# A change to a kernel

A Trainium2 kernel in raw Bass. Each change is traced through the code before it is run; then its result is given, and at the end why.

## The inputs

From the reference program:

~~~python
kernel_name = 'mk_macaron_d1_jaxref_r8_eb19ef'
_drawn_inputs = setup_inputs
def setup_inputs(seed: int=0):
    np.random.seed(seed)
    _w = jnp.asarray
    def _L0_attn_setup():
        import jax, jax.numpy as jnp
        import numpy as np
        B, T, C, H = (4, 256, 128, 16)
        D = C // H
        SCALE = float(np.sqrt(C / H))
        key = jax.random.key(seed)
        ks = jax.random.split(key, 6)
        s = 0.02
        return {'X': jax.random.normal(ks[0], (B, T, C), dtype=jnp.float32), 'Wq': jax.random.normal(ks[1], (C, C), dtype=jnp.float32) * s, 'Wk': jax.random.normal(ks[2], (C, C), dtype=jnp.float32) * s, 'Wv': jax.random.normal(ks[3], (C, C), dtype=jnp.float32) * s, 'Wo': jax.random.normal(ks[4], (C, C), dtype=jnp.float32) * s, 'bo': jax.random.normal(ks[5], (C,), dtype=jnp.float32) * s}
    _L0_attn_in = _L0_attn_setup()
    def _L0_ffn_setup():
        import jax, jax.numpy as jnp
        import numpy as np
        BLOCK = 16
        _GRID = jnp.array([0.0, 0.5, 1.0, 1.5, 2.0, 3.0, 4.0, 6.0], dtype=jnp.float32)
        _MID = jnp.array([0.25, 0.75, 1.25, 1.75, 2.5, 3.5, 5.0], dtype=jnp.float32)
        def fp4_quant_dequant(x):
            shape = x.shape
            xb = x.reshape(shape[:-1] + (shape[-1] // BLOCK, BLOCK))
            scale = jnp.max(jnp.abs(xb), axis=-1, keepdims=True) / 6.0
            scale = jnp.maximum(scale, jnp.float32(1e-12))
            xn = xb / scale
            idx = jnp.searchsorted(_MID, jnp.abs(xn))
            q = _GRID[idx] * jnp.sign(xn) * scale
            return q.reshape(shape)
        def fp4_linear(x, w):
            xq = fp4_quant_dequant(x)
            wq = fp4_quant_dequant(w)
            return jnp.einsum('bsk,nk->bsn', xq, wq)
        key = jax.random.key(seed)
        k1, k2, k3, k4 = jax.random.split(key, 4)
        H, I = (128, 352)
        x = jax.random.normal(k1, (4, 512, H), dtype=jnp.float32)
        w_gate = jax.random.normal(k2, (I, H), dtype=jnp.float32) * 0.02
        w_up = jax.random.normal(k3, (I, H), dtype=jnp.float32) * 0.02
        w_down = jax.random.normal(k4, (H, I), dtype=jnp.float32) * 0.02
        return {'x': x, 'w_gate': w_gate, 'w_up': w_up, 'w_down': w_down}
    _L0_ffn_in = _L0_ffn_setup()
    _d = {'L0_attn_X': _L0_attn_in['X'], 'L0_attn_Wq': _L0_attn_in['Wq'], 'L0_attn_Wk': _L0_attn_in['Wk'], 'L0_attn_Wv': _L0_attn_in['Wv'], 'L0_attn_Wo': _L0_attn_in['Wo'], 'L0_attn_bo': _L0_attn_in['bo'], 'L0_ffn_w_gate': _L0_ffn_in['w_gate'], 'L0_ffn_w_up': _L0_ffn_in['w_up'], 'L0_ffn_w_down': _L0_ffn_in['w_down']}
    _x0 = _d['L0_attn_X']
    _d['L0_attn_X'] = jax.random.normal(jax.random.fold_in(jax.random.key(seed), 1), (16, 256, 128), dtype=_x0.dtype)
    del _x0
    return _d
def setup_inputs(seed=0):
    import zlib
    import numpy as np
    out = dict(_drawn_inputs(seed))
    spreads = {}
    factors = {'L0_attn_Wq': 8.0,
     'L0_attn_Wk': 8.0,
     'L0_attn_Wv': 7.223,
     'L0_attn_Wo': 7.073,
     'L0_ffn_w_gate': 5.66,
     'L0_ffn_w_up': 5.501,
     'L0_ffn_w_down': 5.522}
    for name, (base, spread) in spreads.items():
        noise = np.random.default_rng([zlib.crc32(name.encode()), seed]).standard_normal(out[name].shape)
        drawn = base * np.exp(spread * noise) if base else spread * noise
        out[name] = jnp.asarray(drawn.astype(out[name].dtype))
    for name, factor in factors.items():
        out[name] = (out[name] * factor).astype(out[name].dtype)
    return out
~~~

## The kernel

This version passes the check below. Parts that the changes do not touch are left out, as marked.

~~~python
from contextlib import ExitStack
import numpy as np
import concourse.bass as bass
from concourse import mybir
F32 = mybir.dt.float32
BF16 = mybir.dt.bfloat16
I16 = mybir.dt.int16
ALU = mybir.AluOpType
ACT = mybir.ActivationFunctionType
AX_X = mybir.AxisListType.X
P = 128
T = 256
NT = T // P
H = 16
D = 8
BLOCK = 16
HG = 4
GROUPS = H // HG
CHUNKS = 3 * GROUPS
PARTS = 3
QROWS = PARTS * PARTS * D
SROWS = QROWS + PARTS
VW = 32
EPS = 1e-5
NEG = -1.0e30
SCALE_MIN = 1e-12
BELOW_ONE = float(np.float32(1.0) - np.float32(2.0) ** -24)
# ... lines 28 to 42 stand in the diff
    "lnN xT bias stack qk split",
    "v",
    "S0 S1 S2 S3 S4 S5 S6 S7",
    "S8 S9 S10 S11 nmS nm ST0",
    "ST1 ST2 ST3 ST4 ST5 AV0 ST6 ST7 AV1 ST8 ST9 ST10 ST11 AV2",
    "AV3 oT0 oT1 yT",
    "wo",
)) for step in steps.split()}
ATT_ORDER = """
ST1 ST2 S8 lnN AV3 S9 v S10 ST3 xT wo S11 nmS ST4 ST5 AV0 ST6 oT0 ST7 bias nm stack S0 qk AV1
split S1 S2 ST8 ST9 lnS S3 oT1 ST10 lnA S4 lnE ST11 S5 yT ST0 S6 AV2 S7
""".split()
ATT_UNROLL = 4
PART_TURNS = 2
# ... lines 57 to 59 left out
assert sorted(FFN_ORDER) == sorted(FFN_LAG) and sorted(ATT_ORDER) == sorted(ATT_LAG)
ATT_BANK = {"xT": "at0", "qk": "at0", "v": "at1", "nm": "at1", "oT0": "at0", "oT1": "at1", "yT": "at1", "wo": "at1"}
# ... lines 62 to 64 left out
SERIES = {k: (k, 0, 1) for k in ("xT", "qk", "v", "nm", "yT", "wo")}
# ... lines 66 to 72 left out
def bank_user_before(step, it, batches):
# ... lines 74 to 77 left out
    if not isinstance(it, int):
# ... lines 79 to 85 left out
def first(b, n):
    return isinstance(b, int) and b < n
def wait_apart(eng, semaphore, n, passed):
    eng.wait_ge(semaphore, n)
    if not isinstance(n, int):
        eng.sem_inc(passed, 1)
class Pipeline:
    def __init__(self, order, lag, unroll, batches, steps):
        self.order, self.lag, self.unroll, self.batches, self.steps = order, lag, unroll, batches, steps
        depth = max(lag.values())
# ... lines 96 to 98 left out
    def iteration(self, it, turn):
        for name in self.order:
            b = it - self.lag[name]
            if name in self.steps and not (isinstance(it, int) and not 0 <= b < self.batches):
                self.steps[name](b, (turn - self.lag[name]) % self.unroll, it)
    def peeled(self, its):
        for it in its:
# ... lines 106 to 113 left out
    hand_over(ffn1, att, FFN_TO_ATT)
    att.loop(eng)
    hand_over(att, ffn2, ATT_TO_FFN)
    ffn2.loop(eng)
    ffn2.peeled(range(ffn2.end, ffn2.stop))
def hand_over(a, b, mix):
    at = [a.end, 0]
    for n in mix:
        (a, b)[n].peeled([at[n]])
        at[n] += 1
    assert at == [a.stop, b.start]
def macaron_kernel(nc, X, Wq, Wk, Wv, Wo, bo, Wg, Wu, Wd, out):
    NB, _, C = X.shape
    I = Wg.shape[0]
# ... lines 128 to 134 stand in the diff
    x_dram = X.rearrange("b (j p) c -> p b j c", p=P)
    out_dram = out.rearrange("b (j p) c -> p b j c", p=P)
    ctx = ExitStack()
    with ctx:
        def sb(name, shape, dt=F32, home=ctx):
            return home.enter_context(nc.sbuf_tensor(name, shape, dt))
        def sem(name):
            return ctx.enter_context(nc.semaphore(name))
        x_all = sb("x_all", [P, NB, NT, C])
        ident = sb("ident", [P, P])
        ident_bf = sb("ident_bf", [P, P], BF16)
        zeros_bf = sb("zeros_bf", [P, HG, P], BF16)
        causal = sb("causal", [P, HG, P], BF16)
# ... lines 148 to 153 stand in the diff
        wguT = sb("wguT", [P, 2, I])
        wdT = sb("wdT", [P, KT, C])
        class QuantBuffers:
            def __init__(self, n, m, turns, home=ctx):
                self.m, self.blocks = m, m // BLOCK
                self.amax, self.inv = (sb(f"{n}_{k}", [P, m // BLOCK], F32, home) for k in ("amax", "inv"))
                self.scale = sb(f"{n}_scale", [P, turns, m // BLOCK], F32, home)
                self.normed = sb(f"{n}_normed", [P, m], F32, home)
                self.odd, self.exps, self.magic, self.sum = (
                    sb(f"{n}_{k}", [P, m], BF16, home) for k in ("odd", "exps", "magic", "sum"))
                self.grid = sb(f"{n}_grid", [P, turns, m], BF16, home)
                self.out = sb(f"{n}_out", [P, turns, m], F32, home)
# ... lines 166 to 176 stand in the diff
                self.rstd_ready = sem(f"{n}_rstd_ready")
                self.mean_neg_ready = sem(f"{n}_mean_neg_ready")
                self.shift_ready = sem(f"{n}_shift_ready")
                self.out_ready = sem(f"{n}_out_ready")
        wn = 3 * KT * P
        weights_only = ExitStack()
        w_raw, wquant = sb("w_raw", [P, wn], home=weights_only), QuantBuffers("w", wn, 1, weights_only)
        weights_only.close()
        probs = sb("probs", [P, CHUNKS, 512])
        oT = sb("oT", [P, OT_TURNS, GROUPS, T])
        fln = NormBuffers("fln", 2)
        xquant = QuantBuffers("xq", NT * C, 2)
        hquant = QuantBuffers("hq", NT * I, 2)
        f_xT = sb("f_xT", [P, 2, T])
        f_silu = sb("f_silu", [P, NT, I])
        f_h = sb("f_h", [P, NT, I])
        f_hT = sb("f_hT", [P, KT, T])
        aln = NormBuffers("aln", 1)
# ... lines 195 to 212 left out
        class FfnBanks:
            def __init__(self, gate, up, xT, hT, dn):
                self.gate, self.up, self.xT, self.hT, self.dn = gate, up, xT, hT, dn
        ffn1_ps = FfnBanks(gate=(st0, s0), up=(at1, s1), xT=at0, hT=(ot0, ot1), dn=st1)
        ffn2_ps = FfnBanks(gate=(s1, st1), up=(st0, ot0), xT=s0, hT=(ot1, at0), dn=at1)
        X_CHUNKS = [(0, 2), (2, NB)]
        x_loaded = [sem(f"x_loaded{i}") for i in range(len(X_CHUNKS))]
        w_cleared, w_loaded, wa_loaded, bias_loaded = sem("w_cleared"), sem("w_loaded"), sem("wa_loaded"), sem("bias_loaded")
        wqk_ready, consts, ones_ready, ones_stacked = sem("wqk_ready"), sem("consts"), sem("ones_ready"), sem("ones_stacked")
        wT_filled, wT_read = sem("wT_filled"), sem("wT_read")
        f_xT_filled, f_xT_read = sem("f_xT_filled"), sem("f_xT_read")
        gu_filled = [sem(f"gu{j}_filled") for j in range(NT)]
        silu_ready = [sem(f"gu{j}_silu_ready") for j in range(NT)]
        h_ready = [sem(f"gu{j}_h_ready") for j in range(NT)]
        hT_filled = [sem(f"hT{j}_filled") for j in range(NT)]
        hT_read = [sem(f"hT{j}_read") for j in range(NT)]
        dn_filled, x_ready = sem("dn_filled"), sem("x_ready")
        series = sorted({name for name, _, _ in SERIES.values()})
        filled = {k: sem(f"{k}_filled") for k in series}
        taken = {k: sem(f"{k}_taken") for k in series}
        parts1_ready, parts2_ready, parts3_ready = (
# ... lines 234 to 240 stand in the diff
        @block.sync
        def _(sp):
            def load_x(n):
                lo, hi = X_CHUNKS[n]
                sp.dma_start(x_all[:, lo:hi], x_dram[:, lo:hi]).then_inc(x_loaded[n], 16)
            load_x(0)
            raw = w_raw[:, :].rearrange("p (t c) -> p t c", c=P)
            for n, w in ((0, Wg), (KT, Wu)):
                sp.dma_start(raw[:, n:n + KT - 1, :], w[0:(KT - 1) * P, :].rearrange("(t p) c -> p t c", p=P)).then_inc(w_loaded, 16)
                sp.dma_start(raw[0:KLAST, n + KT - 1, :], w[(KT - 1) * P:I, :]).then_inc(w_loaded, 16)
            sp.dma_start(w_raw[:, 2 * KT * P:2 * KT * P + I], Wd).then_inc(w_loaded, 16)
            load_x(1)
            for n, w in enumerate((Wq, Wk, Wv, Wo)):
                sp.dma_start(wqkvo[:, n, :], w).then_inc(wa_loaded, 16)
            for j in range(NT):
                sp.dma_start(bias2[:, j, :], bo.rearrange("(o c) -> o c", o=1).to_broadcast([P, C])).then_inc(bias_loaded, 16)
            sp.wait_ge(ones_ready, 1)
            sp.dma_start(k_stack[QROWS:SROWS, :, :, :].rearrange("p s h t -> p (s h) t"),
                         ones[:, :].unsqueeze(1).to_broadcast([PARTS, ATT_UNROLL * H, T])).then_inc(ones_stacked, 16)
# ... lines 260 to 274 left out
                wait_apart(sp, taken["nm"], b + 1, passed_sp)
                if not first(b, ATT_UNROLL):
                    wait_apart(sp, filled["ST"], CHUNKS * (b - ATT_UNROLL + 1), passed_sp)
                sp.dma_start(q_stack[QROWS:SROWS, s, :, :], nmT[:, s, :]).then_inc(nm_loaded, 16)
            att = Pipeline(ATT_ORDER, ATT_LAG, ATT_UNROLL, NB, {"stack": stack, "nm": load_nm})
            att.peeled(range(att.start))
            att.loop(sp)
            att.peeled(range(att.end, att.stop))
            with sp.Fori(0, NB, 1) as b:
                wait_apart(sp, x_ready, b + NB + 1, passed_sp)
                sp.dma_start(out_dram[:, b, :, :], x_all[:, b, :, :]).then_inc(stored, 16)
            sp.wait_ge(stored, 16 * NB)
        @block.gpsimd
        def _(pool):
# ... lines 289 to 298 stand in the diff
                                    base=0, pattern=[[-1, P]], channel_multiplier=1).then_inc(consts, 1)
            nc.gpsimd.affine_select(out=causal[:, :, :], in_=zeros_bf[:, :, :], compare_op=ALU.is_ge, fill=NEG,
                                    base=0, pattern=[[0, HG], [-1, P]], channel_multiplier=1).then_inc(consts, 1)
# ... lines 302 to 309 stand in the diff
                nc.gpsimd.tensor_tensor(ln.shift[:, :], ln.mean_neg[:, :], ln.rstd[:, :], ALU.mult).then_inc(ln.shift_ready, 1)
            def rescale(q, n, s):
                pool.wait_ge(q.step, QSTEPS * (n + 1))
                nc.gpsimd.tensor_tensor(
                    q.out[:, s, :].rearrange("p (n k) -> p n k", k=BLOCK), q.grid[:, s, :].rearrange("p (n k) -> p n k", k=BLOCK),
                    q.scale[:, s, :].unsqueeze(2).to_broadcast([P, q.blocks, BLOCK]), ALU.mult).then_inc(q.ready, 1)
            def ffn(base, ps):
                def x_rescale(b, s, it):
# ... lines 318 to 328 stand in the diff
                nc.gpsimd.tensor_tensor(qk_parts[:, s % PART_TURNS, 2, :], qk_rest[:, :], qk_parts[:, s % PART_TURNS, 1, :],
                                        ALU.subtract).then_inc(parts3_ready, 1)
            def bias(b, s, it):
                pool.wait_ge(aln.out_ready, NT * (b + 1))
                nc.gpsimd.tensor_tensor(x_all[:, b, :, :], x_all[:, b, :, :], bias2[:, :, :], ALU.add).then_inc(bias_added, 1)
            def mask(c):
                r = c % 3
                heads, stride = (2, T) if r < 2 else (HG, P)
                def f(b, s, it):
                    wait_apart(pool, taken["ST"], CHUNKS * b + c + 1, passed_pool)
                    v = probs[:, c, :].rearrange("p (h q) -> p h q", q=stride)[:, :, 0:P]
                    nc.gpsimd.affine_select(out=v, in_=v, compare_op=ALU.is_ge, fill=0.0, base=0,
                                            pattern=[[0, heads], [1, P]], channel_multiplier=-1).then_inc(masked, 1)
                return f
            ffn1, ffn2 = ffn(0, ffn1_ps), ffn(NB, ffn2_ps)
# ... lines 344 to 351 left out
            pool_steps = {"lnE": lambda b, s, it: inverse_std(aln, b), "split": third_parts, "bias": bias}
            pool_steps.update({f"ST{c}": mask(c) for c in range(CHUNKS)})
            all_phases(pool, ffn1, Pipeline(ATT_ORDER, ATT_LAG, ATT_UNROLL, NB, pool_steps), ffn2, 1)
        @block.scalar
        def _(act):
            def norm_apply(ln, turn, n, b, out_used):
                act.wait_ge(ln.shift_ready, n + 1)
                if out_used:
                    act.wait_ge(*out_used)
                for j in range(NT):
                    nc.scalar.activation(ln.out[:, turn, C * j:C * j + C], x_all[:, b, j, :], ACT.Identity,
                                         scale=ln.rstd[:, j:j + 1], bias=ln.shift[:, j:j + 1]).then_inc(ln.out_ready, 1)
            def magic(q, n):
# ... lines 365 to 373 stand in the diff
                    act.wait_ge(dn_filled, b + base + 1)
                    nc.scalar.copy(x_all[:, b, :, :].rearrange("p j c -> p (j c)"), ps.dn[:, 0:NT * C]).then_inc(x_ready, 1)
                def x_copy(b, s, it):
                    act.wait_ge(f_xT_filled, b + base + 1)
                    if base or not first(b, 2):
                        act.wait_ge(gu_filled[NT - 1], b + base - 1)
                    nc.scalar.copy(f_xT[:, s, :], ps.xT[:, 0:T]).then_inc(f_xT_read, 1)
                def gate_silu(j):
                    def f(b, s, it):
                        act.wait_ge(gu_filled[j], b + base + 1)
                        if base or not first(b, 1):
                            act.wait_ge(h_ready[j], b + base)
                        nc.scalar.activation(f_silu[:, j, :], ps.gate[j][:, 0:I], ACT.Silu).then_inc(silu_ready[j], 1)
                    return f
                def h_copy(j):
                    def f(b, s, it):
                        act.wait_ge(hT_filled[j], b + base + 1)
                        if base or not first(b, 1):
                            act.wait_ge(dn_filled, b + base)
                        cols = slice(P * j, P * j + P)
                        nc.scalar.copy(f_hT[:, 0:KT - 1, cols],
# ... lines 395 to 402 stand in the diff
            def wait_filled(step, b):
                k, n = count(step, b)
                act.wait_ge(filled[k], n)
                return att_ps[ATT_BANK[step]], taken[k]
            def a_norm(b, s, it):
                norm_apply(aln, 0, b, b, (filled["xT"], b) if not first(b, 1) else None)
            def a_x_copy(b, s, it):
                ps, done = wait_filled("xT", b)
                if not first(b, 1):
                    act.wait_ge(filled["v"], b)
                nc.scalar.copy(a_xT[:, :], ps[:, 0:T]).then_inc(done, 1)
            def first_parts(b, s, it):
                ps, _ = wait_filled("qk", b)
# ... lines 416 to 434 left out
            def exp(c):
                g = c // 3
                def f(b, s, it):
# ... lines 438 to 440 left out
                    nc.scalar.activation(probs[:, c, :], ps[:, :], ACT.Exp, scale=SCALE).then_inc(done, 1)
# ... lines 442 to 449 left out
            def y_copy(b, s, it):
                ps, done = wait_filled("yT", b)
                if not first(b, 1):
                    act.wait_ge(filled["wo"], b)
                nc.scalar.copy(yT[:, :], ps[:, 0:T]).then_inc(done, 1)
            ffn1, ffn2 = ffn(0, ffn1_ps), ffn(NB, ffn2_ps)
            act.wait_ge(consts, 1)
            nc.scalar.activation(f_silu[:, 0, 0:NT], half_power[:, :], ACT.Silu)
            ffn1.peeled([0, 1])
            act.wait_ge(wT_filled, 1)
            for n in range(2):
                nc.scalar.copy(wguT[:, n, :], banks[n][:, 0:I]).then_inc(wT_read, 1)
            nc.scalar.mul(wdT[:, 0:KT - 1, :], banks[3][:, 0:(KT - 1) * C].rearrange("p (t c) -> p t c", c=C), 0.5).then_inc(wT_read, 1)
            nc.scalar.mul(wdT[0:KLAST, KT - 1, :], banks[3][0:KLAST, (KT - 1) * C:KT * C], 0.5).then_inc(wT_read, 1)
            steps = {"lnN": a_norm, "xT": a_x_copy, "qk": first_parts, "split": second_parts, "v": v_copy, "nm": nm_copy, "yT": y_copy}
            steps.update({f"ST{c}": exp(c) for c in range(CHUNKS)})
            steps.update({f"AV{g}": o_copy(g) for g in range(GROUPS)})
            all_phases(act, ffn1, Pipeline(ATT_ORDER, ATT_LAG, ATT_UNROLL, NB, steps), ffn2, 2)
        @block.vector
        def _(dve):
# ... lines 470 to 514 stand in the diff
            def norm_aggregate(ln, n):
                wait_apart(dve, ln.step, LNSTEPS * n + NT, passed_dve)
                if not first(n, 1):
# ... lines 518 to 526 stand in the diff
                quantise((wquant, 0, 0, w_raw[:, :], None), x_job)
            def round_weights(x_job):
                q = wquant
                round_fp4((q, 0, 0), x_job)
                dve.wait_ge(q.step, QSTEPS)
                nc.vector.tensor_tensor(q.out[:, 0, :].rearrange("p (n k) -> p n k", k=BLOCK),
                                        q.grid[:, 0, :].rearrange("p (n k) -> p n k", k=BLOCK),
                                        q.scale[:, 0, :].unsqueeze(2).to_broadcast([P, q.blocks, BLOCK]), ALU.mult).then_inc(q.ready, 1)
            def ffn(base, ps):
                def x_stats(b, s, it):
                    if base:
                        dve.wait_ge(taken["wo"], b + 1)
                    elif isinstance(b, int):
                        for n, (lo, hi) in enumerate(X_CHUNKS):
                            if lo == b:
                                dve.wait_ge(x_loaded[n], 16)
                    norm_stats(fln, b + base, b)
                def x_job(b, s):
                    dve.wait_ge(fln.out_ready, NT * (b + base + 1))
                    return (xquant, s, b + base, fln.out[:, s, :],
                            (xquant.ready, b + base - 1) if base or not first(b, 2) else None)
                def h_job(b, s):
                    for j in range(NT):
# ... lines 550 to 578 stand in the diff
                        dve.wait_ge(silu_ready[j], n + 1)
                        if base or not first(b, 1):
                            dve.wait_ge(hquant.step, QSTEPS * n)
# ... lines 582 to 589 stand in the diff
                k, n = count(step, b)
                dve.wait_ge(filled[k], n)
                return att_ps[ATT_BANK[step]], taken[k]
            def a_stats(b, s, it):
                dve.wait_ge(x_ready, b + 1)
                norm_stats(aln, b, b)
            def rest(b, s, it):
                dve.wait_ge(parts1_ready, b + 1)
                if not first(b, 1):
                    dve.wait_ge(parts3_ready, b)
                nc.vector.tensor_tensor(qk_rest[:, :], att_ps[ATT_BANK["qk"]][:, :], qk_parts[:, s % PART_TURNS, 0, :],
                                        ALU.subtract).then_inc(taken["qk"], 1)
            def row_max(c):
                def f(b, s, it):
# ... lines 604 to 606 left out
                    j, h0, n = (0, 4 * c, 4) if c < 4 else (1, 2 * (c - 4), 2)
                    nc.vector.tensor_reduce(nm[:, j, h0:h0 + n], ps[:, :].rearrange("p (h k) -> p h k", h=n), AX_X,
                                            ALU.max, negate=True).then_inc(done, 1)
                return f
            def split_max(b, s, it):
# ... lines 612 to 616 left out
                nc.vector.tensor_tensor(nm_rest[:, :, :], nm[:, :, :], nm_parts[:, :, 0, :], ALU.subtract).then_inc(nm_step, 1)
# ... lines 618 to 620 left out
                nc.vector.tensor_tensor(nm_parts[:, :, 2, :], nm_rest[:, :, :], nm_parts[:, :, 1, :], ALU.subtract).then_inc(nm_step, 1)
            def normalise(j):
                def f(b, s, it):
                    ps, done = wait_filled(f"oT{j}", b)
                    v = ps[:, :].rearrange("p (h w) -> p h w", w=VW)
                    if not first(b, 1):
                        dve.wait_ge(filled["yT"], b)
                    nc.vector.reciprocal(row_inv[:, j, :], v[:, :, D]).then_inc(inv_ready, 1)
                    dve.wait_ge(inv_ready, NT * b + j + 1)
                    nc.vector.tensor_tensor(y[:, j, :].rearrange("p (h d) -> p h d", d=D), v[:, :, 0:D],
                                            row_inv[:, j, :].unsqueeze(2).to_broadcast([P, H, D]), ALU.mult).then_inc(done, 1)
                return f
            def wo_add(b, s, it):
                ps, done = wait_filled("wo", b)
                dve.wait_ge(bias_added, b + 1)
                xb = x_all[:, b, :, :].rearrange("p j c -> p (j c)")
# ... lines 637 to 643 stand in the diff
        @block.tensor
        def _(pe):
            pe.wait_ge(consts, 8)
            pe.wait_ge(wquant.ready, 1)
            wt = wquant.out[:, 0, :].rearrange("p (t c) -> p t c", c=P)
            for n in range(2):
                for t in range(KT):
                    rows = P if t < KT - 1 else KLAST
                    nc.tensor.transpose(banks[n][:, P * t:P * t + rows], wt[0:rows, KT * n + t, :], ident[0:rows, 0:rows])
            for t in range(KT):
                rows = P if t < KT - 1 else KLAST
                last = nc.tensor.transpose(banks[3][0:rows, C * t:C * t + C], wt[:, 2 * KT + t, 0:rows], ident[:, :])
            last.then_inc(wT_filled, 1)
            pe.wait_ge(wT_read, 4)
            def ffn(base, ps):
                def x_transpose(b, s, it):
                    n = b + base
                    if base and first(b, 1):
                        pe.wait_ge(taken["S"], CHUNKS * NB)
                    pe.wait_ge(xquant.ready, n + 1)
                    if base or not first(b, 1):
                        pe.wait_ge(f_xT_read, n)
                    for j in range(NT):
                        last = nc.tensor.transpose(ps.xT[:, P * j:P * j + P], xquant.out[:, s, C * j:C * j + C], ident[:, :])
                    last.then_inc(f_xT_filled, 1)
                def gate_up(j):
                    def f(b, s, it):
                        n = b + base
                        if base and first(b, 1):
                            pe.wait_ge(taken["ST"], CHUNKS * NB)
                            pe.wait_ge(taken["AV"], GROUPS * NB - 1)
# ... lines 675 to 681 left out
                def h_transpose(j):
                    def f(b, s, it):
                        n = b + base
                        if base and first(b, 1):
                            pe.wait_ge(taken["AV"], GROUPS * NB)
                            pe.wait_ge(taken["oT"], NT * NB - 1)
                        pe.wait_ge(hquant.ready, n + 1)
                        if base or not first(b, 1):
                            pe.wait_ge(hT_read[j], 2 * n)
                        for t in range(KT):
                            k = P if t < KT - 1 else KLAST
                            last = nc.tensor.transpose(ps.hT[j][0:k, P * t:P * t + P],
                                                       hquant.out[:, s, I * j + P * t:I * j + P * t + k], ident[:, :])
                        last.then_inc(hT_filled[j], 1)
                    return f
                def down(b, s, it):
# ... lines 698 to 700 left out
                    if base and first(b, 1):
                        pe.wait_ge(taken["wo"], NB)
                    for j in range(NT):
                        pe.wait_ge(hT_read[j], 2 * (n + 1))
                        for t in range(KT):
                            k = P if t < KT - 1 else KLAST
                            last = nc.tensor.matmul(ps.dn[:, C * j:C * j + C], f_hT[0:k, t, P * j:P * j + P], wdT[0:k, t, :],
                                                    start=(t == 0), stop=False)
                        last = nc.tensor.matmul(ps.dn[:, C * j:C * j + C], ident[:, :], x_all[:, b, j, :], start=False, stop=True)
                    last.then_inc(dn_filled, 1)
                steps = {"xT": x_transpose, "dn": down}
                for j in range(NT):
                    steps.update({f"gu{j}": gate_up(j), f"hT{j}": h_transpose(j)})
                return Pipeline(FFN_ORDER, FFN_LAG, FFN_UNROLL, NB, steps)
            def bank_for(step, b, it):
                user = bank_user_before(step, it, NB)
# ... lines 717 to 719 left out
                elif ATT_BANK[step] == "at0":
                    pe.wait_ge(f_xT_read, NB)
                elif ATT_BANK[step] in ("at1", "s0", "s1"):
                    for ready in h_ready:
                        pe.wait_ge(ready, NB)
                else:
                    pe.wait_ge(x_ready, NB)
                return att_ps[ATT_BANK[step]], filled[SERIES[step][0]]
            def a_x_transpose(b, s, it):
                ps, done = bank_for("xT", b, it)
                pe.wait_ge(aln.out_ready, NT * (b + 1))
                for j in range(NT):
                    last = nc.tensor.transpose(ps[:, P * j:P * j + P], aln.out[:, 0, C * j:C * j + C], ident[:, :])
                last.then_inc(done, 1)
            def qk(b, s, it):
# ... lines 735 to 737 left out
                pe.wait_ge(taken["xT"], b + 1)
# ... lines 739 to 741 left out
            def v(b, s, it):
                ps, done = bank_for("v", b, it)
                pe.wait_ge(taken["xT"], b + 1)
# ... lines 745 to 747 left out
            def scores(c):
                j, h0, n = (0, 4 * c, 4) if c < 4 else (1, 2 * (c - 4), 2)
                keys = P * (j + 1)
                def f(b, s, it):
# ... lines 752 to 756 left out
                    for h in range(n):
                        last = nc.tensor.matmul(ps[:, keys * h:keys * h + keys], q_stack[0:QROWS, s, h0 + h, P * j:P * j + P],
                                                k_stack[0:QROWS, s, h0 + h, 0:keys], start=False, stop=(h == n - 1),
# ... lines 760 to 815 left out
            def wo(b, s, it):
                ps, done = bank_for("wo", b, it)
# ... lines 818 to 821 left out
            steps = {"xT": a_x_transpose, "qk": qk, "v": v, "nm": nm_transpose, "yT": y_transpose, "wo": wo}
            steps.update({f"S{c}": scores(c) for c in range(CHUNKS)})
            steps.update({f"ST{c}": scores_T(c) for c in range(CHUNKS)})
            steps.update({f"AV{g}": attend(g) for g in range(GROUPS)})
            steps.update({f"oT{j}": o_transpose(j) for j in range(NT)})
            all_phases(pe, ffn(0, ffn1_ps), Pipeline(ATT_ORDER, ATT_LAG, ATT_UNROLL, NB, steps), ffn(NB, ffn2_ps))
# ... lines 828 to 845 left out
~~~

## The check

Each version is built for the chip and then run in the instruction-level simulator with its race detector on. The run must end, and the outputs must be finite and agree with the reference within bounds. A version can fail by a data race, a semaphore race, a deadlock, NaN or inf, wrong values, a read of memory that it has not written, or a refusal by the build. The simulator fills memory that was never written with NaN and refuses most reads of bytes that still belong to an earlier tile.

## Change 1, to the kernel above

~~~diff
--- before.py
+++ after.py
@@ -28,15 +28,16 @@
 EXP_BITS = 0x4080
 MAGIC_MUL, MAGIC_ADD = 48.0, 80.0
 QSTEPS = 8
-QEXPS = 6
+QSCALE, QINV, QNORMED, QODD, QEXPS, QSUM = 2, 3, 4, 5, 6, 7
 FFN_LAG = {step: lag for lag, steps in enumerate((
     "lnS lnA lnE lnN",
-    "xq xr",
+    "xq xo xs xg xr",
     "xT gu0 h0 gu1 h1",
-    "hq hr",
+    "hq hi hn hm hr",
     "hT0 hT1 dn",
 )) for step in steps.split()}
-FFN_ORDER = "xT lnS hq lnA lnE xq gu0 xr hr h0 hT0 gu1 lnN hT1 dn h1".split()
+FFN_ORDER = "xT hq hi hn xo hm lnS xs lnA lnE xq gu0 xr hr h0 hT0 gu1 lnN hT1 dn h1 xg".split()
+FFN_AHEAD = FFN_LAG["hq"] - FFN_LAG["xq"]
 FFN_UNROLL = 2
 ATT_LAG = {step: lag for lag, steps in enumerate((
     "lnS lnA lnE",
@@ -128,7 +129,7 @@
     KT = -(-I // P)
     KLAST = I - (KT - 1) * P
     SCALE = 1.0 / float(np.sqrt(C / H))
-    LNSTEPS = 2 * NT + 1
+    LNSTEPS = 2 * NT
     N_STORED = 3
     N_LOADED = 2
     assert C == P == H * D and X.shape[1] == T
@@ -148,6 +149,7 @@
         ones = sb("ones", [PARTS, T], BF16)
         half_power = sb("half_power", [P, NT])
         minus_one = sb("minus_one", [P, NT])
+        one, eps = sb("one", [P, 1]), sb("eps", [P, NT])
         bias2 = sb("bias2", [P, NT, C])
         wqkvo = sb("wqkvo", [P, 4, C])
         wqk = sb("wqk", [P, 2, D, H])
@@ -166,11 +168,14 @@
                 self.step = sem(f"{n}_step")
                 self.magic_ready = sem(f"{n}_magic_ready")
                 self.ready = sem(f"{n}_ready")
+            def blocks_of(self, values):
+                return values.rearrange("p (n k) -> p n k", k=BLOCK)
         class NormBuffers:
             def __init__(self, n, turns):
                 self.stats, self.mv = sb(f"{n}_stats", [P, NT, 6]), sb(f"{n}_mv", [P, NT, 2])
                 self.var_eps, self.rstd = sb(f"{n}_var_eps", [P, NT]), sb(f"{n}_rstd", [P, NT])
                 self.mean_neg = sb(f"{n}_mean_neg", [P, NT])
+                self.var_ready = sem(f"{n}_var_ready")
                 self.out = sb(f"{n}_out", [P, turns, NT * C])
                 self.shift = sb(f"{n}_shift", [P, NT])
                 self.step = sem(f"{n}_step")
@@ -234,7 +239,7 @@
             sem("parts1_ready"), sem("parts2_ready"), sem("parts3_ready"))
         parts_stored, stacks_loaded, bias_added = sem("parts_stored"), sem("stacks_loaded"), sem("bias_added")
         nm_step, nm_loaded, masked, inv_ready = sem("nm_step"), sem("nm_loaded"), sem("masked"), sem("inv_ready")
-        stored = sem("stored")
+        stored, one_ready = sem("stored"), sem("one_ready")
         passed_sp, passed_pool, passed_dve, passed_pe = sem("passed_sp"), sem("passed_pool"), sem("passed_dve"), sem("passed_pe")
         CONSTS = 10
         block = ctx.enter_context(nc.Block())
@@ -289,10 +294,13 @@
             nc.gpsimd.memset(ones[:, :], 1.0).then_inc(ones_ready, 1)
             nc.gpsimd.memset(half_power[:, :], -0.5).then_inc(consts, 1)
             nc.gpsimd.memset(minus_one[:, :], -1.0).then_inc(consts, 1)
+            nc.gpsimd.memset(one[:, :], 1.0).then_inc(one_ready, 1)
+            nc.gpsimd.memset(eps[:, :], EPS).then_inc(one_ready, 1)
             nc.gpsimd.memset(ident[:, :], 0.0).then_inc(consts, 1)
             nc.gpsimd.memset(ident_bf[:, :], 0.0).then_inc(consts, 1)
             nc.gpsimd.memset(zeros_bf[:, :, :], 0.0).then_inc(consts, 1)
             pool.wait_ge(consts, 5)
+            pool.wait_ge(one_ready, 2)
             nc.gpsimd.affine_select(out=ident[:, :], in_=ident[:, :], compare_op=ALU.not_equal, fill=1.0,
                                     base=0, pattern=[[-1, P]], channel_multiplier=1).then_inc(consts, 1)
             nc.gpsimd.affine_select(out=ident_bf[:, :], in_=ident_bf[:, :], compare_op=ALU.not_equal, fill=1.0,
@@ -302,8 +310,10 @@
             def inverse_std(ln, n):
                 pool.wait_ge(ln.step, LNSTEPS * (n + 1))
                 nc.gpsimd.tensor_tensor(ln.mean_neg[:, :], ln.mv[:, :, 0], minus_one[:, :], ALU.mult).then_inc(ln.mean_neg_ready, 1)
+                nc.gpsimd.tensor_tensor(ln.var_eps[:, :], ln.mv[:, :, 1], eps[:, :], ALU.add).then_inc(ln.var_ready, 1)
                 if not first(n, 1):
                     pool.wait_ge(ln.out_ready, NT * n)
+                pool.wait_ge(ln.var_ready, n + 1)
                 nc.gpsimd.tensor_tensor(ln.rstd[:, :], ln.var_eps[:, :], half_power[:, :], ALU.pow).then_inc(ln.rstd_ready, 1)
                 pool.wait_ge(ln.rstd_ready, n + 1)
                 pool.wait_ge(ln.mean_neg_ready, n + 1)
@@ -318,11 +328,15 @@
                     if base or not first(b, 2):
                         pool.wait_ge(f_xT_filled, b + base - 1)
                     rescale(xquant, b + base, s)
+                def h_inverse(b, s, it):
+                    q, n = hquant, b + base
+                    pool.wait_ge(q.step, QSTEPS * n + QSCALE)
+                    nc.gpsimd.tensor_tensor(q.inv[:, :], one[:, :].to_broadcast([P, q.blocks]), q.scale[:, s, :], ALU.divide).then_inc(q.step, 1)
                 def h_rescale(b, s, it):
                     if base or not first(b, 2):
                         pool.wait_ge(hT_filled[NT - 1], b + base - 1)
                     rescale(hquant, b + base, s)
-                steps = {"lnE": lambda b, s, it: inverse_std(fln, b + base), "xr": x_rescale, "hr": h_rescale}
+                steps = {"lnE": lambda b, s, it: inverse_std(fln, b + base), "xr": x_rescale, "hi": h_inverse, "hr": h_rescale}
                 return Pipeline(FFN_ORDER, FFN_LAG, FFN_UNROLL, NB, steps)
             def third_parts(b, s, it):
                 pool.wait_ge(parts2_ready, b + 1)
@@ -365,9 +379,14 @@
                 act.wait_ge(q.step, QSTEPS * n + QEXPS)
                 nc.scalar.activation(q.magic[:, :], q.exps[:, :], ACT.Copy, scale=MAGIC_MUL, bias=MAGIC_ADD).then_inc(q.magic_ready, 1)
             def ffn(base, ps):
-                def magic_weights(b, s, it):
+                def magic_alone(b, s, it):
                     if not base and first(b, 1):
                         magic(wquant, 0)
+                    if first(b, FFN_AHEAD):
+                        magic(xquant, b + base)
+                def magic_x(b, s, it):
+                    if not first(b, FFN_AHEAD):
+                        magic(xquant, b + base)
                 def x_norm(b, s, it):
                     norm_apply(fln, s, b + base, b, (xquant.step, QSTEPS * (b + base - 1)) if base or not first(b, 2) else None)
                 def down(b, s, it):
@@ -395,8 +414,8 @@
                                        ps.hT[j][:, 0:(KT - 1) * P].rearrange("p (t c) -> p t c", c=P)).then_inc(hT_read[j], 1)
                         nc.scalar.copy(f_hT[0:KLAST, KT - 1, cols], ps.hT[j][0:KLAST, (KT - 1) * P:KT * P]).then_inc(hT_read[j], 1)
                     return f
-                steps = {"xT": x_copy, "lnN": x_norm, "xq": magic_weights,
-                         "hq": lambda b, s, it: magic(hquant, b + base), "dn": down}
+                steps = {"xT": x_copy, "lnN": x_norm, "xq": magic_alone, "xo": magic_x,
+                         "hm": lambda b, s, it: magic(hquant, b + base), "dn": down}
                 for j in range(NT):
                     steps.update({f"gu{j}": gate_silu(j), f"hT{j}": h_copy(j)})
                 return Pipeline(FFN_ORDER, FFN_LAG, FFN_UNROLL, NB, steps)
@@ -470,45 +489,49 @@
             for n in range(2):
                 nc.vector.memset(w_raw[KLAST:P, (KT * n + KT - 1) * P:(KT * n + KT) * P], 0.0).then_inc(w_cleared, 1)
             nc.vector.memset(w_raw[:, 2 * KT * P + I:3 * KT * P], 0.0).then_inc(w_cleared, 1)
+            def wait_step(q, n, k):
+                dve.wait_ge(q.step, QSTEPS * n + k)
+            def take_amax(q, s, n, src, released):
+                nc.vector.tensor_reduce(q.amax[:, :], q.blocks_of(src), AX_X, ALU.max, apply_absolute_value=True).then_inc(q.step, 1)
+            def take_scale(q, s, n, src, released):
+                wait_step(q, n, 1)
+                if released:
+                    dve.wait_ge(*released)
+                nc.vector.tensor_scalar(q.scale[:, s, :], q.amax[:, :], 1.0 / 6.0, SCALE_MIN, ALU.mult, ALU.max).then_inc(q.step, 1)
+            def take_inverse(q, s, n, src, released):
+                wait_step(q, n, QSCALE)
+                nc.vector.reciprocal(q.inv[:, :], q.scale[:, s, :]).then_inc(q.step, 1)
+            def normalise_blocks(q, s, n, src, released):
+                wait_step(q, n, QINV)
+                nc.vector.scalar_tensor_tensor(out=q.blocks_of(q.normed[:, :]), in0=q.blocks_of(src), scalar=BELOW_ONE,
+                                               in1=q.inv[:, :].unsqueeze(2).to_broadcast([P, q.blocks, BLOCK]),
+                                               op0=ALU.mult, op1=ALU.mult).then_inc(q.step, 1)
+            def take_odd(q, n):
+                wait_step(q, n, QNORMED)
+                upper = q.normed[:, :].bitcast(I16).rearrange("p (n two) -> p n two", two=2)[:, :, 1]
+                nc.vector.tensor_scalar(q.odd[:, :].bitcast(I16), upper, 1, None, ALU.bitwise_or).then_inc(q.step, 1)
+            def take_exps(q, n):
+                wait_step(q, n, QODD)
+                nc.vector.tensor_scalar(q.exps[:, :].bitcast(I16), q.odd[:, :].bitcast(I16), EXP_BITS, None,
+                                        ALU.bitwise_and).then_inc(q.step, 1)
+            def add_magic(q, n):
+                dve.wait_ge(q.magic_ready, n + 1)
+                nc.vector.tensor_tensor(q.sum[:, :], q.odd[:, :], q.magic[:, :], ALU.add).then_inc(q.step, 1)
+            def take_grid(q, s, n):
+                wait_step(q, n, QSUM)
+                nc.vector.tensor_tensor(q.grid[:, s, :], q.sum[:, :], q.magic[:, :], ALU.subtract).then_inc(q.step, 1)
             def quantise(*jobs):
-                def wait(q, n, k):
-                    dve.wait_ge(q.step, QSTEPS * n + k)
-                def blocks(q, src):
-                    return src.rearrange("p (n k) -> p n k", k=BLOCK)
-                for q, s, n, src, released in jobs:
-                    nc.vector.tensor_reduce(q.amax[:, :], blocks(q, src), AX_X, ALU.max, apply_absolute_value=True).then_inc(q.step, 1)
-                for q, s, n, src, released in jobs:
-                    wait(q, n, 1)
-                    if released:
-                        dve.wait_ge(*released)
-                    nc.vector.tensor_scalar(q.scale[:, s, :], q.amax[:, :], 1.0 / 6.0, SCALE_MIN, ALU.mult, ALU.max).then_inc(q.step, 1)
-                for q, s, n, src, released in jobs:
-                    wait(q, n, 2)
-                    nc.vector.reciprocal(q.inv[:, :], q.scale[:, s, :]).then_inc(q.step, 1)
-                for q, s, n, src, released in jobs:
-                    wait(q, n, 3)
-                    nc.vector.scalar_tensor_tensor(out=blocks(q, q.normed[:, :]), in0=blocks(q, src), scalar=BELOW_ONE,
-                                                   in1=q.inv[:, :].unsqueeze(2).to_broadcast([P, q.blocks, BLOCK]),
-                                                   op0=ALU.mult, op1=ALU.mult).then_inc(q.step, 1)
-                for q, s, n, src, released in jobs:
-                    wait(q, n, 4)
-                    upper = q.normed[:, :].bitcast(I16).rearrange("p (n two) -> p n two", two=2)[:, :, 1]
-                    nc.vector.tensor_scalar(q.odd[:, :].bitcast(I16), upper, 1, None, ALU.bitwise_or).then_inc(q.step, 1)
-                for q, s, n, src, released in jobs:
-                    wait(q, n, 5)
-                    nc.vector.tensor_scalar(q.exps[:, :].bitcast(I16), q.odd[:, :].bitcast(I16), EXP_BITS, None,
-                                            ALU.bitwise_and).then_inc(q.step, 1)
+                for step in (take_amax, take_scale, take_inverse, normalise_blocks):
+                    for job in jobs:
+                        step(*job)
+                for step in (take_odd, take_exps):
+                    for q, s, n, src, released in jobs:
+                        step(q, n)
             def round_fp4(*jobs):
                 for q, s, n in jobs:
-                    if q is xquant:
-                        dve.wait_ge(q.step, QSTEPS * n + QEXPS)
-                        nc.vector.tensor_scalar(q.magic[:, :], q.exps[:, :], MAGIC_MUL, MAGIC_ADD, ALU.mult, ALU.add).then_inc(q.magic_ready, 1)
+                    add_magic(q, n)
                 for q, s, n in jobs:
-                    dve.wait_ge(q.magic_ready, n + 1)
-                    nc.vector.tensor_tensor(q.sum[:, :], q.odd[:, :], q.magic[:, :], ALU.add).then_inc(q.step, 1)
-                for q, s, n in jobs:
-                    dve.wait_ge(q.step, QSTEPS * n + QEXPS + 1)
-                    nc.vector.tensor_tensor(q.grid[:, s, :], q.sum[:, :], q.magic[:, :], ALU.subtract).then_inc(q.step, 1)
+                    take_grid(q, s, n)
             def norm_stats(ln, n, b):
                 for j in range(NT):
                     nc.vector.bn_stats(ln.stats[:, j, :], x_all[:, b, j, :]).then_inc(ln.step, 1)
@@ -518,9 +541,6 @@
                     wait_apart(dve, ln.shift_ready, n, passed_dve)
                 for j in range(NT):
                     nc.vector.bn_aggr(ln.mv[:, j, :], ln.stats[:, j, :]).then_inc(ln.step, 1)
-            def norm_variance(ln, n):
-                dve.wait_ge(ln.step, LNSTEPS * n + 2 * NT)
-                nc.vector.tensor_scalar(ln.var_eps[:, :], ln.mv[:, :, 1], EPS, None, ALU.add).then_inc(ln.step, 1)
             def quantise_weights(x_job):
                 dve.wait_ge(w_loaded, 16 * 5)
                 dve.wait_ge(w_cleared, 3)
@@ -550,29 +570,45 @@
                         dve.wait_ge(h_ready[j], b + base + 1)
                     return (hquant, s, b + base, f_h[:, :, :].rearrange("p j i -> p (j i)"),
                             (hquant.ready, b + base - 1) if base or not first(b, 2) else None)
-                ahead = FFN_LAG["hq"] - FFN_LAG["xq"]
                 def quantise_x(b, s, it):
                     if not base and first(b, 1):
                         quantise_weights(x_job(b, s))
-                    elif first(b, ahead):
+                    elif first(b, FFN_AHEAD):
                         quantise(x_job(b, s))
                 def round_x(b, s, it):
                     if not base and first(b, 1):
                         round_weights((xquant, s, b))
-                    elif first(b, ahead):
+                    elif first(b, FFN_AHEAD):
                         round_fp4((xquant, s, b + base))
                 def alone(b):
-                    return isinstance(b, int) and b + ahead >= NB
-                def quantise_both(b, s, it):
+                    return isinstance(b, int) and b + FFN_AHEAD >= NB
+                def scale_both(b, s, it):
+                    h = h_job(b, s)
+                    take_amax(*h)
                     if alone(b):
-                        quantise(h_job(b, s))
+                        take_scale(*h)
                     else:
-                        quantise(h_job(b, s), x_job(b + ahead, (s + ahead) % FFN_UNROLL))
-                def round_both(b, s, it):
-                    if alone(b):
-                        round_fp4((hquant, s, b + base))
-                    else:
-                        round_fp4((xquant, (s + ahead) % FFN_UNROLL, b + base + ahead), (hquant, s, b + base))
+                        x = x_job(b + FFN_AHEAD, (s + FFN_AHEAD) % FFN_UNROLL)
+                        take_amax(*x)
+                        take_scale(*h)
+                        take_scale(*x)
+                        take_inverse(*x)
+                        normalise_blocks(*x)
+                def bits_of_both(b, s, it):
+                    n, x = b + base, b + base + FFN_AHEAD
+                    normalise_blocks(hquant, s, n, f_h[:, :, :].rearrange("p j i -> p (j i)"), None)
+                    if not alone(b):
+                        take_odd(xquant, x)
+                    take_odd(hquant, n)
+                    if not alone(b):
+                        take_exps(xquant, x)
+                    take_exps(hquant, n)
+                def sum_x(b, s, it):
+                    if not first(b, FFN_AHEAD):
+                        add_magic(xquant, b + base)
+                def grid_x(b, s, it):
+                    if not first(b, FFN_AHEAD):
+                        take_grid(xquant, s, b + base)
                 def gate_up(j):
                     def f(b, s, it):
                         n = b + base
@@ -582,8 +618,8 @@
                         nc.vector.tensor_tensor(f_h[:, j, :], f_silu[:, j, :], ps.up[j][:, 0:I], ALU.mult).then_inc(h_ready[j], 1)
                     return f
                 steps = {"lnS": x_stats, "lnA": lambda b, s, it: norm_aggregate(fln, b + base),
-                         "lnE": lambda b, s, it: norm_variance(fln, b + base),
-                         "xq": quantise_x, "xr": round_x, "hq": quantise_both, "hr": round_both}
+                         "xq": quantise_x, "xr": round_x, "hq": scale_both, "hn": bits_of_both, "xs": sum_x, "xg": grid_x,
+                         "hr": lambda b, s, it: round_fp4((hquant, s, b + base))}
                 steps.update({f"h{j}": gate_up(j) for j in range(NT)})
                 return Pipeline(FFN_ORDER, FFN_LAG, FFN_UNROLL, NB, steps)
             def wait_filled(step, b):
@@ -637,7 +673,7 @@
                 nc.vector.tensor_tensor(xb, ps[:, 0:NT * C], xb, ALU.add).then_inc(done, 1)
             ffn1, ffn2 = ffn(0, ffn1_ps), ffn(NB, ffn2_ps)
             steps = {"lnS": a_stats, "lnA": lambda b, s, it: norm_aggregate(aln, b),
-                     "lnE": lambda b, s, it: norm_variance(aln, b), "split": rest, "nmS": split_max, "wo": wo_add}
+                     "split": rest, "nmS": split_max, "wo": wo_add}
             steps.update({f"S{c}": row_max(c) for c in range(CHUNKS)})
             steps.update({f"oT{j}": normalise(j) for j in range(NT)})
             all_phases(dve, ffn1, Pipeline(ATT_ORDER, ATT_LAG, ATT_UNROLL, NB, steps), ffn2)
~~~

### Trace

1. Hunks in order.
   - The step constants get names (QSCALE=2 … QSUM=7). FFN_LAG gains xo, xs, xg at lag 1 and hi, hn, hm at lag 3. FFN_ORDER changes and FFN_AHEAD = 3-1 = 2.
   - LNSTEPS goes from 5 to 4. New tiles are `one` [P,1] and `eps` [P,NT]; new semaphores are `var_ready` and `one_ready`.
   - Pool: two memsets, the eps addition in `inverse_std`, and `h_inverse` with divide.
   - ACT: `xquant.magic` moves here (`magic_alone`, `magic_x`); `hm` replaces `hq`.
   - DVE: `quantise` is split into helpers and `norm_variance` is removed. The new steps are `scale_both`, `bits_of_both`, `sum_x` and `grid_x`.

2. Constants. Pool writes `one` and `eps`, each incrementing `one_ready`, and runs `pool.wait_ge(one_ready, 2)` before any step. Only Pool reads them. `consts` still gets the same increments, so its waits keep their meaning. The new tiles hold 4 and 8 bytes per partition of data, so growth is small.

3. New operands. `one[:, :].to_broadcast([P, q.blocks])` against `q.scale[:, s, :]` is [P,44] on both sides (2*352/16 = 44). All are fp32 in SBUF, which Pool reaches. The Trainium skill does not say whether Pool takes a divide; `pow` already runs there. The value 1/scale is finite because scale is at least 1e-12. For eps, `mv[:, :, 1]` is [P,2] and matches.

4. Norm counts. `bn_stats` gives 2 and `bn_aggr` gives 2, so batch n ends at 4(n+1). `inverse_std` waits on `LNSTEPS * (n + 1)`: 4 for n=0, 64 for n=15. `norm_aggregate` waits on 4n+2. The counts agree.
   - `var_eps` is rewritten for n only after ln.step reached 4(n+1). Those `bn_aggr` waited on `shift_ready` n, and the shift op of n-1 waited on `rstd_ready`, so the old `var_eps` read is over.
   - The read of `var_eps` waits on `var_ready` n+1. `mv` is also protected by `shift_ready`, since shift follows both Pool reads through `mean_neg_ready` and `rstd_ready`.

5. The removed block also took `dve.wait_ge(ln.step, LNSTEPS * n + 2 * NT)`. Does `bn_stats` of n+1 then overwrite `ln.stats` while `bn_aggr` of n reads it?
   - Middle trip: `hq` at iteration it precedes `lnS`, and its `x_job` for batch it-1 waits on `fln.out_ready` 2*it. That count needs shift of it-1, hence the `bn_aggr` pair. Ordered.
   - First trips: at it=0 DVE runs lnS(0), lnA(0). At it=1 the first live DVE step is lnS(1), ahead of xq(0); with b=1 no X_CHUNKS wait applies. So `bn_stats` j=0 follows `bn_aggr` j=1 with no wait.
   - This is a write after a read on one engine. The skill's PSUM page has a strict FIFO queue for VectorE, and on its VectorE page a next op starts only after the pipe drains, unless it is not held. Its measured hazard without a wait is read-after-write, and it warns that the drain is not a visibility fence. Here the later op reads nothing that the earlier one wrote, and the tile reads precede the later write. This closes on queue order, though some risk stays in how strictly the detector treats it.

6. Could ln.step reach 4 by the wrong increment, now that `bn_stats` of n=1 is unwaited? All increments come from DVE, whose queue is FIFO, so the fourth is `bn_aggr` j=1. The passing kernel depends on the same property: `act.wait_ge(consts, 1)` picks the first of several unwaited Pool memsets. The same argument covers `take_grid` of x followed by `take_amax` of the next x.

7. `hquant.step` now has two incrementing engines. For n=0: amax gives 1; scale waits 1, gives 2; Pool `hi` waits 2, gives 3; DVE `hn` waits QINV=3, gives 4; then odd 5, exps 6, sum 7, grid 8. Between 2 and 4 DVE increments only `xquant.step`. Every count has one possible source.
   - `hquant.inv` for n is written after count 8n+2, while the last reader of n-1 gave 8(n-1)+4. Closed.
   - `hquant.scale` slot s is rewritten after `hquant.ready` reaches n-1, so rescale n-2 has read it. `h_inverse` n-2 precedes that rescale through the step count.

8. `f_h` is read again in `hn`, after `hq`. Its next writers h0 and h1 run later in the same iteration. They wait on `hquant.step` at `QSTEPS * n`, a count that `hr` of batch n-1 completes earlier in the iteration. Closed.

9. x pipeline. At it=3 `hq` has b=0 and handles x batch 2; `xo`, `xs`, `xg` have b=2. The slots agree: (turn-3+2)%2 = (turn-1)%2. Batches 0 and 1 use `xq`/`xr`, with magic issued by `magic_alone`, wquant first as DVE expects.
   - Middle, it=8: x batch 7 goes through hq, hn, xo, xs, xg. Last, it=16: hq b=13 gives x=15 and xg b=15. At it=17, `alone(14)` is true, and xs with b=16 is outside the range.
   - `xquant.magic` is written by ACT after 8n+6, which includes grid n-1, its last reader. `exps` is rewritten after 8n+5, beyond a sum that waited on `magic_ready`. `sum` is rewritten after `magic_ready` n+1, which also follows grid n-1.
   - The `grid` slot is protected by the earlier wait in `take_scale` on `xquant.ready` n-1.

10. Does the late `xg` deadlock? Pool at it=8 runs hi(5), lnE(8), xr(7), hr(5). xr(7) waits for DVE xg(7), which follows h0(6) and h1(6).
   - Those need gu(6), which needs x ready 6 from Pool at it=7. PE's hT0(4) needs `hquant.ready` 5 from hr(4), also at it=7. No DVE wait before xg needs Pool's hr(5).
   - DVE hn waits on hi(5), which Pool issues first. hi needs only the scale; before it `x_job` needs lnN(7), issued by ACT at it=7 after lnE(7).
   - ACT issues xo(7) before hm(5). DVE produces both exps in `hn`, and neither needs a later ACT step. lnN(8) follows lnE(8), whose aggregate comes after xs, with ACT's xo already issued. No cycle appears.

11. Attention norm. `aln` drops its variance in the same way. From lnA to the next lnS in ATT_ORDER, row_max and normalise put DVE waits between in the steady state. The mix at the handover is in left-out lines and is not judged.

12. Values. The eps addition, 1/scale and 48x+80 on ACT are the same arithmetic on another engine. hquant already took its magic from ACT. Small reciprocal differences could only move ties.

13. Forecast: a pass. The riskiest new access is `bn_stats` of batch 1 over `fln.stats` right behind `bn_aggr` of batch 0. DVE queue order covers it at the start, and the `fln.out_ready` wait in `x_job` covers it in the middle trips. Next in risk is the two-engine `hquant.step`, closed by the QSCALE and QINV waits.

Verdict before the run: it passes the check (chance of passing: 70 in 100).

### Result

The version was refused by the build.

~~~text
AssertionError: tensor_tensor on nc.gpsimd: divide with in0 dt.float32, in1 dt.float32 and out dt.float32 has no Pool-engine datapath: with a floating-point out the Pool engine runs only pow, or add, subtract and mult on floating-point inputs (neuron-cc: NCC_IBIR766 "the Pool engine only supports pow/add/subtract/mult for float TensorTensor", or NCC_IXCG966 / NCC_IXCG083 when in0 is a 32- or 64-bit integer); use nc.vector.tensor_tensor
  line 113, in all_phases: ffn1.peeled(range(done, ffn1.start))
  line 107, in peeled: self.iteration(it, it)
  line 104, in iteration: self.steps[name](b, (turn - self.lag[name]) % self.unroll, it)
  line 334, in h_inverse: nc.gpsimd.tensor_tensor(q.inv[:, :], one[:, :].to_broadcast([P, q.blocks]), q.scale[:, s, :], ALU.divide).then_inc(q.step, 1)
~~~

## Trying a fix

The message names `tensor_tensor` on `nc.gpsimd`: with a float32 output the Pool engine runs only pow, add, subtract and mult, so `ALU.divide` has no datapath. Its line 334 is the new `h_inverse`, reached through the peeled iterations. `one`, `hquant.scale` and `hquant.inv` are all float32 there. Step 3 took the working `pow` as support for divide, but the operation set of a Pool `tensor_tensor` with a float32 output is fixed and has no divide. No other printed Pool instruction divides. A repair that keeps the move to Pool has to supply 1/scale there and still give the third `hquant.step` increment. Raising scale to the power -1 does both. `minus_one` already holds the exponent, and its memset is among the five that `pool.wait_ge(consts, 5)` counts. Returning the work to `nc.vector` would undo the move to Pool.

~~~diff
--- before.py
+++ after.py
@@ -332,5 +332,5 @@
                     q, n = hquant, b + base
                     pool.wait_ge(q.step, QSTEPS * n + QSCALE)
-                    nc.gpsimd.tensor_tensor(q.inv[:, :], one[:, :].to_broadcast([P, q.blocks]), q.scale[:, s, :], ALU.divide).then_inc(q.step, 1)
+                    nc.gpsimd.tensor_tensor(q.inv[:, :], q.scale[:, s, :], minus_one[:, 0:1].to_broadcast([P, q.blocks]), ALU.pow).then_inc(q.step, 1)
                 def h_rescale(b, s, it):
                     if base or not first(b, 2):
~~~

The operation is now one that the message allows, with [P,44] on each side and the same increment, so QSCALE and QINV keep their counts. Scale is at least 1e-12, so the power is finite. Its rounding may differ from a reciprocal's and move a rare rounding tie. The larger risk is a fault hidden until now: the build stopped before the simulator could judge the unwaited `bn_stats` behind `bn_aggr`. A pass is more likely than not. Chance of passing: 68 in 100.

The patched version failed with a data race.

~~~text
RaceCondition: Single-core race (core 0)
WRITE(fln_stats) without proper synchronization with prior op READ(fln_stats) which is DVE instruction #6, but this WRITE is only synchronized with DVE instructions through #5.
Prior Instruction I-2991 : DVE BNStatsAggregate wait:S[fln_step]>=2 out=[dt.float32@fln_mv_set:[[4, 128], [1, 2]]] in=[dt.float32@fln_stats_set:[[12, 128], [1, 6]]]  update:S[fln_step]++1
Current Instruction I-2993 : DVE BNStats out=[dt.float32@fln_stats_set:[[12, 128], [1, 6]]] in=[dt.float32@x_all_set+256:[[4096, 128], [1, 128]]]  update:S[fln_step]++1
~~~

### A second try, on top of the first

The first fault is gone: the build accepted `pow`, and a race that the refusal hid now shows. DVE `BNStats` I-2993 writes `fln_stats`, while DVE instruction #6, the `BNStatsAggregate` I-2991, reads it; the write is synchronized only through #5. These are `bn_stats` of batch 1 and a `bn_aggr` of batch 0, as its wait for `fln_step` 2 shows. Step 5 named the pair but closed it on queue order, which the detector does not accept. Change 1 removed `norm_variance` and with it the wait for both `bn_aggr`. A repair can supply a wait for `LNSTEPS * n` before `bn_stats` of n. `norm_stats` is the place, because both `fln` and `aln` pass through it, and `wait_apart` is the form that `norm_aggregate` uses on this semaphore.

~~~diff
--- before.py
+++ after.py
@@ -534,4 +534,6 @@
                     take_grid(q, s, n)
             def norm_stats(ln, n, b):
+                if not first(n, 1):
+                    wait_apart(dve, ln.step, LNSTEPS * n, passed_dve)
                 for j in range(NT):
                     nc.vector.bn_stats(ln.stats[:, j, :], x_all[:, b, j, :]).then_inc(ln.step, 1)
~~~

Before batch n, `ln.step` ends at 4n: batch 1 waits for 4, which both `bn_stats` and both `bn_aggr` of batch 0 supply. All four stand earlier in DVE's queue, so the wait cannot deadlock, and it covers `aln` too. The new increments go to `passed_dve` only. The other reused quantiser tiles already have counted waits behind their last readers. What remains is a further hidden race or a wrong value from `pow`, so a pass is likely. Chance of passing: 77 in 100.

The patched version passed the check.

The run confirms both parts together: the build takes `pow` on Pool with values in bounds, and the wait in `norm_stats` satisfies the race detector; it was not run on a chip. The patch cures both faults and keeps the inverse on Pool. It leaves `one` written but unread. The end of `norm_aggregate` could have held the wait too. No run reported a fault on `aln`.

## Why change 1 failed

Two rules decide the case. The first is the build's: a Pool `tensor_tensor` with a floating-point output has only pow, add, subtract and mult, so `ALU.divide` is refused before any wait or value matters. Before the change, `nc.vector.reciprocal` took the inverse.

The second is the race detector's: a DVE write must be ordered by a wait or an explicit drain behind an earlier DVE instruction's read of the same bytes, even though both stand in one engine's queue. Before the change, `norm_variance` waited for both `bn_aggr` ahead of the next `bn_stats`; its removal took that order away.

On a chip. The build refuses this version, so no program exists and nothing reaches a chip.

The trace in hindsight. Step 3 inferred the legality of one operation from another. The printed code gave a warning: no other printed Pool call divides, and the existing inverse was on `nc.vector.reciprocal`. Step 12 repeated the assumption by calling 1/scale the same arithmetic on another engine, and step 13 did not rank the divide as a risk.

Step 5 found the unwaited `bn_stats` of batch 1 but closed it on queue order, and the first try's run showed that the detector does not accept that. Step 13 repeated that closure when it said that DVE queue order covers the start.

To carry over. When a change moves an arithmetic step to `nc.gpsimd.tensor_tensor`, check the ALU operation itself against the Pool engine's floating-point list of pow, add, subtract and mult. Another operation such as `pow` being accepted there does not show that `divide` is. When a change removes an instruction, ask which later reads and writes its wait had ordered, and whether another wait still orders them; the race detector did not take the order of DVE's queue in place of that wait.
